# A change to a kernel

A Trainium2 kernel in Tile. Each change is traced through the code before it is run; then its result is given, and at the end why.

## The inputs

From the reference program:

~~~python
kernel_name = 'mk_prb_d1_jaxref_r8_c9dc63'
_drawn_inputs = setup_inputs
def setup_inputs(seed: int=0):
    np.random.seed(seed)
    _w = jnp.asarray
    def _L0_attn_setup():
        import jax, jax.numpy as jnp
        import numpy as np
        HEADS = 16
        SCALE = 8.0
        EPS = 1e-12
        def _l2norm(t):
            n = jnp.sqrt(jnp.sum(t * t, axis=-1, keepdims=True))
            return t / jnp.maximum(n, EPS)
        key = jax.random.key(seed)
        k0, k1, k2, k3, k4 = jax.random.split(key, 5)
        b, n, d = (1, 512, 128)
        w_scale = 1.0 / np.sqrt(d)
        return {'x': jax.random.normal(k0, (b, n, d), dtype=jnp.float32), 'Wq': jax.random.normal(k1, (d, d), dtype=jnp.float32) * w_scale, 'Wk': jax.random.normal(k2, (d, d), dtype=jnp.float32) * w_scale, 'Wv': jax.random.normal(k3, (d, d), dtype=jnp.float32) * w_scale, 'Wo': jax.random.normal(k4, (d, d), dtype=jnp.float32) * w_scale}
    _L0_attn_in = _L0_attn_setup()
    def _L0_ffn_setup():
        import jax, jax.numpy as jnp
        import numpy as np
        B, S, H, M, E, K = (4, 256, 128, 512, 8, 2)
        key = jax.random.key(seed)
        ks = jax.random.split(key, 6)
        x = jax.random.normal(ks[0], (B, S, H), dtype=jnp.float32)
        Wr = jax.random.normal(ks[1], (E, H), dtype=jnp.float32) * (1.0 / np.sqrt(H))
        W1 = jax.random.normal(ks[2], (E, M, H), dtype=jnp.float32) * np.sqrt(2.0 / (H + M))
        b1 = jax.random.normal(ks[3], (E, M), dtype=jnp.float32) * 1e-06
        W2 = jax.random.normal(ks[4], (E, H, M), dtype=jnp.float32) * np.sqrt(2.0 / (H + M))
        b2 = jax.random.normal(ks[5], (E, H), dtype=jnp.float32) * 1e-06
        return {'x': x, 'Wr': Wr, 'W1': W1, 'b1': b1, 'W2': W2, 'b2': b2}
    _L0_ffn_in = _L0_ffn_setup()
    _d = {'L0_attn_x': _L0_attn_in['x'], 'L0_attn_Wq': _L0_attn_in['Wq'], 'L0_attn_Wk': _L0_attn_in['Wk'], 'L0_attn_Wv': _L0_attn_in['Wv'], 'L0_attn_Wo': _L0_attn_in['Wo'], 'L0_ffn_Wr': _L0_ffn_in['Wr'], 'L0_ffn_W1': _L0_ffn_in['W1'], 'L0_ffn_b1': _L0_ffn_in['b1'], 'L0_ffn_W2': _L0_ffn_in['W2'], 'L0_ffn_b2': _L0_ffn_in['b2']}
    _x0 = _d['L0_attn_x']
    _d['L0_attn_x'] = jax.random.normal(jax.random.fold_in(jax.random.key(seed), 1), (16, 512, 128), dtype=_x0.dtype)
    del _x0
    return _d
def setup_inputs(seed=0):
    import zlib
    import numpy as np
    out = dict(_drawn_inputs(seed))
    spreads = {}
    factors = {}
    for name, (base, spread) in spreads.items():
        noise = np.random.default_rng([zlib.crc32(name.encode()), seed]).standard_normal(out[name].shape)
        drawn = base * np.exp(spread * noise) if base else spread * noise
        out[name] = jnp.asarray(drawn.astype(out[name].dtype))
    for name, factor in factors.items():
        out[name] = (out[name] * factor).astype(out[name].dtype)
    return out
~~~

## The kernel

This version passes the check below.

~~~python
from contextlib import ExitStack
from types import SimpleNamespace
import concourse.bass as bass
import concourse.tile as tile
from concourse import mybir
from concourse.bass import ts
from concourse.masks import make_identity
from concourse._compat import with_exitstack
F32 = mybir.dt.float32
I32 = mybir.dt.int32
AF = mybir.ActivationFunctionType
ALU = mybir.AluOpType
AX = mybir.AxisListType
PSUM = bass.MemoryType.PSUM
HEADS = 16
SCALE = 8.0
L2_EPS = 1e-12
LN_EPS = 1e-5
@with_exitstack
def attention_moe_kernel(
    ctx: ExitStack,
    tc: tile.TileContext,
    x: bass.AP,
    wq: bass.AP,
    wk: bass.AP,
    wv: bass.AP,
    wo: bass.AP,
    wrT: bass.AP,
    w1T: bass.AP,
    b1T: bass.AP,
    w2T: bass.AP,
    b2: bass.AP,
    out: bass.AP,
):
    nc = tc.nc
    B, S, D = x.shape
    E = wrT.shape[1]
    M = w1T.shape[2]
    P = 128
    NC = S // P
    NM = M // P
    DH = D // HEADS
    VW = 12
    TB = 32
    NQKV = 3 * D
    NG = 4
    GB = 4
    LAG = 2
    PAIR = 5
    PER = NG // 2 * PAIR
    T = B * S
    NT = B * NC
    BT = 2 * P
    NB = 2 * T // BT + E - 1
    NR = 3
    NFILL = -(-NB * BT // (P * NR))
    SLOTS = NFILL * P * NR
    ROW = D + 4
    FIRST = B - 2
    AHEAD = (FIRST - 1) // 2
    const = ctx.enter_context(tc.tile_pool(name="const", bufs=1))
    keep = ctx.enter_context(tc.tile_pool(name="keep", bufs=1))
    x_sb = []
    def load_x(b):
        t = keep.tile([P, NC, D], F32, tag=f"x{b}", name=f"x{b}")
        nc.sync.dma_start(t, x[b].rearrange("(c p) d -> p c d", p=P))
        x_sb.append(t)
    wall = const.tile([P, NQKV], F32, name="wall")
    wr_sb = const.tile([P, 32], F32, name="wr_sb")
    wo_sb = const.tile([P, D], F32, name="wo_sb")
    b1_sb = const.tile([P, E, NM], F32, name="b1_sb")
    nc.vector.memset(wr_sb, 0.0)
    nc.scalar.dma_start(wr_sb[:, :E], wrT)
    for n, w in enumerate((wq, wk, wv)):
        nc.scalar.dma_start(wall[:, n * D : (n + 1) * D], w)
    nc.scalar.dma_start(wo_sb, wo)
    nc.scalar.dma_start(b1_sb, b1T)
    for b in range(B):
        load_x(b)
    dram = ctx.enter_context(
        tc.tile_pool(name="dram", bufs=1, space=bass.MemoryType.DRAM)
    )
    slots = dram.tile([SLOTS, ROW], F32, name="slots")
    results = dram.tile([2 * T, D], F32, name="results")
    ident = const.tile([P, P], F32, name="ident")
    make_identity(nc, ident)
    hm4 = const.tile([P, NG, P // (NG * DH)], F32, name="hm4")
    nc.gpsimd.memset(hm4, 1.0)
    for sign, base in ((1, 0), (-1, DH - 1)):
        nc.gpsimd.affine_select(
            out=hm4,
            in_=hm4,
            compare_op=ALU.is_ge,
            fill=0.0,
            base=base,
            pattern=[[-sign * DH, NG], [-sign * NG * DH, P // (NG * DH)]],
            channel_multiplier=sign,
        )
    hmask = const.tile([P, NG], F32, name="hmask")
    nc.vector.tensor_reduce(hmask, hm4, AX.X, ALU.add)
    causal = const.tile([P, P], F32, name="causal")
    nc.gpsimd.memset(causal, 1.0)
    nc.gpsimd.affine_select(
        out=causal, in_=causal, compare_op=ALU.is_ge, fill=0.0, base=0,
        pattern=[[1, P]], channel_multiplier=-1,
    )
    tri = const.tile([P, E, E], F32, name="tri")
    nc.gpsimd.memset(tri, 1.0)
    nc.gpsimd.affine_select(
        out=tri,
        in_=tri,
        compare_op=ALU.is_gt,
        fill=0.0,
        base=0,
        pattern=[[1, E], [-1, E]],
        channel_multiplier=0,
    )
    xnT2 = [
        keep.tile([P, 2, S], F32, tag=f"xnT{b}", name=f"xnT{b}") for b in range(0, B, 2)
    ]
    xnT = [xnT2[b // 2][:, b % 2] for b in range(B)]
    pos = keep.tile([P, 2, NT], I32, name="pos")
    bexp = keep.tile([P, NB], F32, name="bexp")
    bexp_i = keep.tile([P, NB], I32, name="bexp_i")
    bias1 = keep.tile([P, NB, NM], F32, name="bias1")
    pool = lambda name, bufs, **kw: ctx.enter_context(
        tc.tile_pool(name=name, bufs=bufs, **kw)
    )
    p1 = pool("p1", 1)
    p2 = pool("p2", 2)
    sm = pool("sm", 2)
    exp_p = pool("exp_p", 4)
    ps_sim = pool("ps_sim", 3, space=PSUM)
    ps_av = pool("ps_av", 1, space=PSUM)
    ps_m = pool("ps_m", 1, space=PSUM)
    av = ps_av.tile([P, S], F32, name="av")
    nc.vector.memset(av, 0.0)
    def misc(name):
        return ps_m.tile([P, 512], F32, tag="misc", name=name)
    def SIM(name):
        return ps_sim.tile([P, 2, S], F32, tag="sim", name=name)[:, 0]
    vaugs = [
        p1.tile([P, NC, HEADS, VW], F32, tag=f"vaug{n}", name=f"vaug{n}") for n in range(2)
    ]
    rctx = ExitStack()
    rs = rctx.enter_context(tc.tile_pool(name="rs", bufs=1))
    rows_all = rs.tile([P, NT, ROW], F32, name="rows")
    rows = [rows_all[:, b * NC : (b + 1) * NC] for b in range(B)]
    lg = rs.tile([P, NT, E], F32, name="lg")
    wsel = rs.tile([P, 2, NT], F32, name="wsel")
    sels = [rs.tile([P, NT, E], F32, tag=f"sel{k}", name=f"sel{k}") for k in range(2)]
    st = rs.tile([P, NT, 6], F32, name="st")
    rstd = rs.tile([P, NT], F32, name="rstd")
    shift = rs.tile([P, NT], F32, name="shift")
    ones = rs.tile([P, P], F32, name="ones")
    upper = rs.tile([P, P], F32, name="upper")
    iota_b = rs.tile([P, NB], F32, name="iota_b")
    steps_bt = rs.tile([P, T // BT], F32, name="steps_bt")
    back_e = rs.tile([P, E], F32, name="back_e")
    def scratch(name, n):
        return rs.tile([P, NB * E], F32, tag="scratch", name=name, bufs=2)[:, :n]
    def stats(b):
        for c in range(NC):
            nc.vector.bn_stats(st[:, b * NC + c], x_sb[b][:, c])
    def newton(y, var, t, steps=3):
        for _ in range(steps):
            nc.vector.tensor_mul(t, y, y)
            nc.vector.tensor_mul(t, t, var)
            nc.vector.scalar_tensor_tensor(y, t, 1.5, y, ALU.add, ALU.mult)
    def guess(y, var):
        nc.vector.tensor_scalar(
            y.bitcast(I32), var.bitcast(I32), -0.5, float(0x5F3759DF), ALU.mult, ALU.add
        )
        nc.vector.tensor_single_scalar(var, var, -0.5, ALU.mult)
    def scales(b0, b1, root):
        cols = slice(b0 * NC, b1 * NC)
        n = (b1 - b0) * NC
        have = {}
        even, odd = st[:, cols, 1], st[:, cols, 4]
        def variance():
            dif = have["dif"] = sm.tile([P, n], F32, tag="dif", name=f"dif{b0}")
            var = have["var"] = sm.tile([P, n], F32, tag="var", name=f"var{b0}")
            nc.vector.tensor_sub(dif, even, odd)
            nc.vector.tensor_mul(var, dif, dif)
            nc.vector.scalar_tensor_tensor(
                var, var, D / 4.0, st[:, cols, 2], ALU.mult, ALU.add
            )
            nc.vector.tensor_add(var, var, st[:, cols, 5])
            nc.vector.tensor_scalar(var, var, 1.0 / D, LN_EPS, ALU.mult, ALU.add)
            if root:
                nc.scalar.activation(var, var, AF.Sqrt)
        def first():
            guess(rstd[:, cols], have["var"])
            newton(rstd[:, cols], have["var"], have["dif"], 1)
        def second():
            newton(rstd[:, cols], have["var"], have["dif"], 2)
        def shifts():
            if root:
                nc.vector.reciprocal(rstd[:, cols], have["var"])
            dif = have["dif"]
            nc.vector.tensor_add(dif, even, odd)
            nc.vector.scalar_tensor_tensor(
                shift[:, cols], dif, -0.5, rstd[:, cols], ALU.mult, ALU.mult
            )
        return [variance, shifts] if root else [variance, first, second, shifts]
    def normalise(b, engines):
        for c, engine in enumerate(engines):
            i = b * NC + c
            to, what = rows[b][:, c, :D], x_sb[b][:, c]
            by, less = rstd[:, i : i + 1], shift[:, i : i + 1]
            if engine is nc.scalar:
                nc.scalar.activation(to, what, AF.Identity, bias=less, scale=by)
            elif engine is nc.vector:
                nc.vector.tensor_scalar(to, what, by, less, ALU.mult, ALU.add)
            else:
                on_pool(nc.gpsimd.tensor_scalar, to, what, by, less, ALU.mult, ALU.add)
    def turn_x(b, bank, copy):
        for c in range(NC):
            nc.tensor.transpose(bank[:, ts(c, P)], rows[b][:, c, :D], ident)
        copy(xnT[b], bank)
    turned = {}
    def logits(b0):
        lt = misc(f"lt{b0}")
        for g in range(GB):
            nc.tensor.matmul(
                lt[32 * g : 32 * g + 32], wr_sb, xnT[b0 + g], start=True, stop=True
            )
        ltT = turned[b0] = scratch(f"ltT{b0}", S)
        nc.vector.tensor_copy(ltT, lt)
    def turn_logits(b0):
        ltT = turned.pop(b0)
        pt = misc(f"lg{b0}")
        for c in range(NC):
            nc.tensor.transpose(pt[:, ts(c, P)], ltT[:, ts(c, P)], ident)
        nc.vector.tensor_copy(
            lg[:, b0 * NC : (b0 + GB) * NC].rearrange("p (g c) e -> p c g e", g=GB),
            pt.rearrange("p (c g w) -> p c g w", g=GB, w=32)[:, :, :, :E],
        )
    def route():
        three = [P, NT, E]
        wide = lambda t: t.unsqueeze(2).to_broadcast(three)
        tops = [rs.tile([P, NT], F32, name=f"mx{k}") for k in range(2)]
        at = rs.tile([P, NT], F32, name="at")
        have = {}
        def per_expert(name):
            return scratch(name, NT * E).rearrange("p (n e) -> p n e", e=E)
        def best(k):
            seen = have["rest"] if k else lg
            nc.vector.tensor_reduce(tops[k], seen, AX.X, ALU.max)
            val = have["val"] = per_expert(f"val{k}")
            nc.vector.tensor_tensor(val, seen, wide(tops[k]), ALU.is_equal)
        def pick(k):
            val = have["val"]
            nc.vector.tensor_mul(val, val, back_e.unsqueeze(1).to_broadcast(three))
            nc.vector.tensor_reduce(at, val, AX.X, ALU.max)
        def mark(k):
            nc.vector.tensor_tensor(sels[k], have["val"], wide(at), ALU.is_equal)
            if not k:
                nc.vector.tensor_scalar(
                    rows_all[:, :, D + 1], at, -1.0, float(E), ALU.mult, ALU.add
                )
                rest = have["rest"] = per_expert("rest")
                nc.vector.scalar_tensor_tensor(
                    rest, sels[0], -3.0e38, lg, ALU.mult, ALU.add
                )
        def weights():
            pr = have["pr"] = per_expert("pr")
            nc.vector.tensor_sub(pr, lg, wide(tops[0]))
            for k in range(2):
                nc.vector.tensor_sub(wsel[:, k], tops[k], tops[0])
        def exps():
            nc.scalar.activation(have["pr"], have["pr"], AF.Exp)
            nc.scalar.activation(wsel, wsel, AF.Exp)
        def shares():
            sums = have["sums"] = rs.tile([P, NT], F32, name="sums")
            each = sums.unsqueeze(1).to_broadcast([P, 2, NT])
            nc.vector.tensor_reduce(sums, have["pr"], AX.X, ALU.add)
            nc.vector.reciprocal(sums, sums)
            nc.vector.tensor_mul(wsel, wsel, each)
        def gates():
            sums = have["sums"]
            nc.vector.tensor_add(sums, wsel[:, 0], wsel[:, 1])
            nc.vector.reciprocal(sums, sums)
            nc.vector.tensor_mul(rows_all[:, :, D + 2], wsel[:, 0], sums)
            nc.vector.tensor_sub(wsel[:, 1], wsel[:, 1], wsel[:, 0])
            nc.vector.tensor_mul(rows_all[:, :, D + 3], wsel[:, 1], sums)
        picks = [lambda f=f, k=k: f(k) for k in range(2) for f in (best, pick, mark)]
        return picks + [weights, exps, shares, gates]
    def place():
        have = {}
        def per_expert(name, n=NT):
            return scratch(name, n * E).rearrange("p (n e) -> p n e", e=E)
        def new(name, shape):
            return rs.tile(shape, F32, tag=name, name=name)
        def taken():
            both = have["both"] = per_expert("both")
            nc.vector.tensor_add(both, sels[0], sels[1])
        def count():
            counted = misc("counted")
            cnt = have["cnt"] = new("cnt", [NT, E])
            for e in range(E):
                nc.tensor.matmul(
                    counted[:NT, e : e + 1], have["both"][:, :, e], ones[:, 0:1],
                    start=True, stop=True,
                )
            nc.vector.tensor_copy(cnt, counted[:NT, :E])
        def total():
            total = misc("total")
            nc.tensor.matmul(total[:, :E], ones[:NT], have["cnt"], start=True, stop=True)
            tot = have["tot"] = new("tot", [P, E])
            nc.vector.tensor_copy(tot, total[:, :E])
        def starts():
            many = T // BT
            more = scratch("more", E * many).rearrange("p (e n) -> p e n", n=many)
            nblk, start, end = (new(n, [P, E]) for n in ("nblk", "start", "end"))
            nc.vector.tensor_tensor(
                more,
                have["tot"].unsqueeze(2).to_broadcast([P, E, many]),
                steps_bt.unsqueeze(1).to_broadcast([P, E, many]),
                ALU.is_gt,
            )
            nc.vector.tensor_reduce(nblk, more, AX.X, ALU.add)
            sq = new("sq", [P, E, E])
            nc.vector.tensor_mul(sq, tri, nblk.unsqueeze(1).to_broadcast([P, E, E]))
            nc.vector.tensor_reduce(start, sq, AX.X, ALU.add)
            nc.vector.tensor_add(end, start, nblk)
            nc.vector.tensor_single_scalar(start, start, float(BT), ALU.mult)
            have.update(start=start, end=end)
        def earlier():
            have["early"] = per_expert("early")[:NT]
            nc.vector.tensor_mul(
                have["early"],
                have["cnt"].unsqueeze(1).to_broadcast([NT, NT, E]),
                upper[:NT, :NT].unsqueeze(2).to_broadcast([NT, NT, E]),
            )
        def slot():
            ahead = misc("ahead").rearrange("p (n e) -> p n e", e=E)
            nc.tensor.matmul(ahead, upper, have["both"], start=True, stop=False)
            nc.tensor.matmul(ahead, ones[:NT], have["early"], start=False, stop=True)
            have["slot"] = per_expert("slot")
            nc.vector.tensor_add(
                have["slot"], ahead,
                have["start"].unsqueeze(1).to_broadcast([P, NT, E]),
            )
        def choose(k):
            mine = per_expert(f"mine{k}")
            at = new("slot_k", [P, NT])
            nc.vector.tensor_mul(mine, have["slot"], sels[k])
            nc.vector.tensor_reduce(at, mine, AX.X, ALU.add)
            nc.vector.tensor_copy(pos[:, k], at)
            if k:
                sends.extend(
                    lambda k=k, i=i: send(k, i) for i in range(NT) for k in range(2)
                )
        def ended():
            past = have["past"] = per_expert("past", NB)
            nc.vector.tensor_tensor(
                past,
                iota_b.unsqueeze(2).to_broadcast([P, NB, E]),
                have["end"].unsqueeze(1).to_broadcast([P, NB, E]),
                ALU.is_ge,
            )
        def owners():
            nc.vector.tensor_reduce(bexp, have["past"], AX.X, ALU.add)
            nc.vector.tensor_scalar_min(bexp, bexp, float(E - 1))
            nc.vector.tensor_copy(bexp_i, bexp)
        def own():
            have["own"] = per_expert("own", NB)
            nc.vector.tensor_tensor(
                have["own"],
                bexp.unsqueeze(2).to_broadcast([P, NB, E]),
                iota_b[:, :E].unsqueeze(1).to_broadcast([P, NB, E]),
                ALU.is_equal,
            )
        def bias(m):
            have["part"] = per_expert(f"part_m{m}", NB)
            nc.vector.tensor_mul(
                have["part"], have["own"],
                b1_sb[:, :, m].unsqueeze(1).to_broadcast([P, NB, E]),
            )
        def biased(m):
            nc.vector.tensor_reduce(bias1[:, :, m], have["part"], AX.X, ALU.add)
        return [
            taken, count, total, starts, earlier, slot, lambda: choose(0), lambda: choose(1)
        ], [ended, owners, own] + [
            lambda f=f, m=m: f(m) for m in range(NM) for f in (bias, biased)
        ]
    sends = []
    issued = [None, []]
    def on_pool(op, *args, sent=False, **kw):
        with ExitStack() as order:
            if issued[0] is not None:
                order.enter_context(tc.issue_after(issued[0].ins))
            if not sent:
                for dma in issued[1]:
                    order.enter_context(tc.issue_after(dma.ins))
            ins = op(*args, **kw)
        if sent:
            issued[1].append(ins)
        else:
            issued[:] = [ins, []]
        return ins
    def send(k, i):
        dma = on_pool(
            nc.gpsimd.indirect_dma_start,
            slots[:, :],
            bass.IndirectOffsetOnAxis(ap=pos[:, k, i : i + 1], axis=0),
            rows[i // NC][:, i % NC],
            None,
            sent=True,
        )
        apart(dma, "sent")
    def apart(ins, group):
        tc.declare_no_dep(ins.ins, group=group, reason="rows of their own")
        tc.add_to_no_dep_group(group, ins.ins)
    W1, W2, W3 = P, 2 * P, 3 * P
    stages, sums_of = [], []
    for r in range(0, NG, 2):
        stages += [
            ((r, 0, 0),), ((r, 1, 0), (r, 3, W3)), ((r, 2, 0), (r + 1, 2, W2)),
            ((r + 1, 0, 0),), ((r + 1, 1, 0), (r + 1, 3, W3)),
        ]
        n = len(stages) - PAIR
        sums_of += [
            ((n, 0),), ((n + 1, 0), (n + 1, 1)), ((n + 2, 0),),
            ((n + 3, 0), (n + 2, 1)), ((n + 4, 0), (n + 4, 1)),
        ]
    live, plan = {}, {}
    ON_DVE = (1, 4, 6, 9)
    def at_stage(t, step):
        plan.setdefault(t, []).append(step)
    def prep(b):
        t0 = PER * b
        s = live[b] = {}
        s["vaug"] = vaugs[b % 2]
        def proj(c, bank=misc):
            if not c:
                s["qkv"] = p2.tile([P, NC, NQKV], F32, tag="qkv", name=f"qkv{b}")
            pp = bank(f"proj{b}_{c}")
            nc.tensor.matmul(
                pp[:, :NQKV], xnT[b][:, ts(c, P)], wall, start=True, stop=True
            )
            nc.scalar.copy(s["qkv"][:, c], pp[:, :NQKV])
        heads = lambda t: t.rearrange("p c (h d) -> p c h d", d=DH)
        def squares(c):
            if not c:
                s["qkn"] = p1.tile([P, NC, 2 * D], F32, tag="qkn", name=f"qkn{b}")
            qk = s["qkv"][:, c, : 2 * D]
            on_pool(nc.gpsimd.tensor_mul, s["qkn"][:, c], qk, qk)
        def values(c):
            on_pool(
                nc.gpsimd.tensor_copy,
                s["vaug"][:, c : c + 2, :, 0:DH],
                heads(s["qkv"][:, c : c + 2, 2 * D : 3 * D]),
            )
        n = NC * 2 * HEADS
        def sums():
            s["ss"] = sm.tile([P, n], F32, tag="ss", name=f"ss{b}", bufs=1)
            nc.vector.tensor_reduce(
                s["ss"].rearrange("p (c h) -> p c h", c=NC), heads(s["qkn"]), AX.X, ALU.add
            )
        def root_now(meanwhile):
            s["rn"] = sm.tile([P, n], F32, tag="rn", name=f"rn{b}", bufs=1)
            nc.vector.tensor_scalar_max(s["ss"], s["ss"], L2_EPS * L2_EPS)
            nc.scalar.activation(s["ss"], s["ss"], AF.Sqrt)
            meanwhile()
            nc.vector.reciprocal(s["rn"], s["ss"])
        def root_start():
            s["rn"] = sm.tile([P, n], F32, tag="rn", name=f"rn{b}", bufs=1)
            nc.vector.tensor_scalar_max(s["ss"], s["ss"], L2_EPS * L2_EPS)
            guess(s["rn"], s["ss"])
        def root_step():
            t = sm.tile([P, n], F32, tag="t", name=f"t{b}")
            newton(s["rn"], s["ss"], t, 1)
        def scale():
            nc.vector.tensor_mul(
                heads(s["qkn"]),
                heads(s["qkv"][:, :, : 2 * D]),
                s["rn"].rearrange("p (c h) -> p c h", c=NC).unsqueeze(3).to_broadcast(
                    [P, NC, 2 * HEADS, DH]
                ),
            )
        def turn_q():
            pt = misc(f"qt{b}")
            for c in range(NC):
                nc.tensor.transpose(pt[:, ts(c, P)], s["qkn"][:, c, :D], ident)
            s["qT"] = p2.tile([P, S], F32, tag="qT", name=f"qT{b}")
            nc.vector.tensor_copy(s["qT"], pt)
        def turn_k(bank=misc):
            pt = bank(f"kt{b}")
            for c in range(NC):
                nc.tensor.transpose(pt[:, ts(c, P)], s["qkn"][:, c, D:], ident)
            s["kr"] = p1.tile([P, S], F32, tag="turned", name=f"kr{b}")
            nc.vector.tensor_copy(s["kr"], pt)
        def alone(r):
            if not r:
                s["kT"] = p2.tile([P, NG, S], F32, tag="kT", name=f"kT{b}")
            nc.vector.tensor_scalar_mul(s["kT"][:, r], s["kr"], hmask[:, r : r + 1])
        if not b:
            return SimpleNamespace(
                proj=proj, squares=squares, values=values, sums=sums, root_now=root_now,
                scale=scale, turn_q=turn_q, turn_k=turn_k, alone=alone,
            )
        times = (-18, -17, -14, -11) if b > 1 else (-11, -11, -10, -9)
        for c, t in enumerate(times):
            at_stage(t0 + t, lambda c=c: proj(c, SIM if t0 + t < 0 and c else misc))
        for t, step in (
            (-11, lambda: squares(0)), (-11, lambda: squares(1)),
            (-10 + (b == 1), lambda: squares(2)), (-9 + (b == 1), lambda: squares(3)),
            (-8, lambda: values(0)),
            (-7, lambda: values(2)), (-7, sums), (-7, root_start), (-7, root_step),
            (-6, root_step), (-5, root_step), (-4, scale), (-3, turn_q), (-2, turn_k),
            (-2, lambda: alone(0)), (-1, lambda: alone(1)), (0, lambda: alone(2)),
            (b != B - 1, lambda: alone(3)),
        ):
            at_stage(t0 + t, step)
    def scores(b, n):
        s = live[b]
        halves = [
            ps_sim.tile([P, 2, S], F32, tag="sim", name=f"sim{b}_{n}_{h}")
            for h in range(2)
        ]
        for r, j, col in stages[n]:
            for g in range(NG):
                group = slice(32 * g, 32 * g + 32)
                nc.tensor.matmul(
                    halves[g // 2][:, g % 2, col : col + (NC - j) * P],
                    s["kT"][group, r, ts(j, P)],
                    s["qT"][group, j * P :],
                    start=True,
                    stop=True,
                )
        ex = s[n] = exp_p.tile([P, NG, S], F32, tag="ex", name=f"ex{b}_{n}")
        for h, half in enumerate(halves):
            nc.scalar.activation(ex[:, 2 * h : 2 * h + 2], half, AF.Exp, scale=SCALE)
        cols = [col for _, _, col in stages[n]]
        step = (cols[-1] - cols[0] or S) // P
        diag = ex.rearrange("p g (j q) -> p g j q", q=P)[:, :, ::step]
        masks.append((diag, n in ON_DVE and not router and b < FIRST, step == 3))
    def mask(diag, on_dve, apart):
        many = diag.shape[2]
        if on_dve:
            nc.vector.tensor_mul(
                diag, diag,
                causal.unsqueeze(1).unsqueeze(1).to_broadcast([P, NG, many, P]),
            )
            return
        apart = apart or many == 1
        for part in [diag[:, :, i] for i in range(many)] if apart else [diag]:
            on_pool(
                nc.gpsimd.affine_select,
                out=part, in_=part, compare_op=ALU.is_ge, fill=0.0, base=0,
                pattern=[[0, NG], [1, P]] if apart else [[0, NG], [0, 2], [1, P]],
                channel_multiplier=-1,
            )
    def weigh(b, n):
        s = live[b]
        last = n % PAIR in (2, 4)
        for i, (m, part) in enumerate(sums_of[n]):
            r, j, col = stages[m][part]
            for g in range(NG):
                nc.tensor.matmul(
                    av[32 * g : 32 * g + VW, j * P :],
                    s["vaug"][:, j, NG * g + r],
                    s[m][:, g, col : col + (NC - j) * P],
                    start=(j == 0),
                    stop=last and i == len(sums_of[n]) - 1,
                )
        if last:
            if not r:
                s["mid"] = p1.tile([P, NG, S], F32, tag="mid", name=f"mid{b}")
            nc.vector.transpose(s["mid"][:, r], av)
    NB32 = S // TB
    def finish(b):
        t0 = PER * b + PER + LAG
        s = live[b]
        cols = lambda t: t.rearrange("p r (c v) -> p r c v", v=TB)
        def product(r0, r1):
            if not r0:
                s["den"] = sm.tile([P, NG, NB32], F32, tag="den", name=f"den{b}", bufs=1)
                s["o"] = p1.tile([P, NB32, NG, DH], F32, tag="o", name=f"o{b}")
            den, mid = s["den"][:, r0:r1], cols(s["mid"])[:, r0:r1]
            nc.vector.reciprocal(den, mid[:, :, :, DH])
            nc.vector.tensor_mul(
                s["o"][:, :, r0:r1],
                mid[:, :, :, :DH].rearrange("p r c d -> p c r d"),
                den.rearrange("p r c -> p c r").unsqueeze(3).to_broadcast(
                    [P, NB32, r1 - r0, DH]
                ),
            )
        def turn():
            s["oT"] = p1.tile([P, S], F32, tag="turned", name=f"oT{b}")
            nc.vector.transpose(s["oT"], s["o"].rearrange("p c r d -> p (c r d)"))
        def wout():
            po = misc(f"po{b}")
            for c in range(NC):
                nc.tensor.matmul(
                    po[:, ts(c, P)], s["oT"][:, ts(c, P)], wo_sb, start=True, stop=True
                )
            xb = x_sb[b].rearrange("p c d -> p (c d)")
            nc.vector.tensor_add(xb, po, xb)
            store(b)
            if b == B - 1:
                stored.pop(b)()
            del live[b]
        if b == B - 1:
            at_stage(t0 - PAIR, lambda: product(0, 2))
            at_stage(t0 - 1, lambda: product(2, NG))
        else:
            at_stage(t0 - 1, lambda: product(0, NG))
        for n, step in ((0, turn), (2, wout)):
            at_stage(t0 + n, step)
        if b >= FIRST:
            late.append((0, b))
    ep, late = {}, []
    def fetch(i):
        e = nc.sync.value_load(bexp_i[0:1, i : i + 1], min_val=0, max_val=E - 1)
        xg = ep["w_p"].tile([P, 2, ROW], F32, tag="xg", name=f"xg{i}")
        both = xnT2[i % AHEAD]
        w1, w2 = both[:, 0], both[:, 1].rearrange("p (m d) -> p m d", d=D)
        bb = ep["w_p"].tile([P, D], F32, tag="bb", name=f"bb{i}")
        nc.sync.dma_start(
            xg, slots[i * BT : (i + 1) * BT].rearrange("(c p) w -> p c w", p=P)
        )
        nc.sync.dma_start(w1, w1T[:, bass.ds(e, 1)].rearrange("p a m -> p (a m)"))
        nc.sync.dma_start(
            both[:, 1], w2T[:, bass.ds(e, 1)].rearrange("p a m d -> p (a m d)")
        )
        nc.sync.dma_start(bb, b2[bass.ds(e, 1)].to_broadcast([P, D]))
        return dict(xg=xg, w1=w1, w2=w2, bb=bb)
    def turn_rows(i, s):
        pt = misc(f"xgt{i}")
        for c in range(2):
            nc.tensor.transpose(pt[:, ts(c, P)], s["xg"][:, c, :D], ident)
        s["xgT"] = ep["g_p"].tile([P, BT], F32, tag="xgT", name=f"xgT{i}")
        nc.vector.tensor_copy(s["xgT"], pt[:, :BT])
        s["to"] = ep["y_p"].tile([P, 2], I32, tag="to", name=f"to{i}")
        nc.vector.scalar_tensor_tensor(
            s["to"], s["xg"][:, :, D + 1], bexp[:, i : i + 1], s["xg"][:, :, D],
            ALU.not_equal, ALU.add,
        )
        s["gate"] = ep["y_p"].tile([P, 2], F32, tag="gate", name=f"gate{i}")
        nc.vector.scalar_tensor_tensor(
            s["gate"], s["xg"][:, :, D + 1], bexp[:, i : i + 1], s["xg"][:, :, D + 3],
            ALU.not_equal, ALU.mult,
        )
        nc.vector.tensor_add(s["gate"], s["gate"], s["xg"][:, :, D + 2])
    def hidden(i, s):
        half = ps_sim.tile([P, 2, S], F32, tag="sim", name=f"ph{i}")
        ph = half.rearrange("p a (b s) -> p (a b) s", s=BT)
        for m in range(NM):
            nc.tensor.matmul(ph[:, m], s["w1"][:, ts(m, P)], s["xgT"], start=True, stop=True)
        s["gT"] = ep["g_p"].tile([P, NM, BT], F32, tag="gT", name=f"gT{i}")
        for m in range(NM):
            nc.scalar.activation(
                s["gT"][:, m], ph[:, m], AF.Gelu, bias=bias1[:, i, m : m + 1]
            )
    def mix(i, s):
        py = av.rearrange("p (c d) -> p c d", d=D)
        for c in range(2):
            for m in range(NM):
                nc.tensor.matmul(
                    py[:, c], s["gT"][:, m, ts(c, P)], s["w2"][:, m],
                    start=(m == 0), stop=(m == NM - 1),
                )
        y = ep["y_p"].tile([P, 2, D], F32, tag="y", name=f"y{i}")
        nc.vector.tensor_add(
            y, py[:, :2], s["bb"].unsqueeze(1).to_broadcast([P, 2, D])
        )
        nc.vector.tensor_mul(y, y, s["gate"].unsqueeze(2).to_broadcast([P, 2, D]))
        for c in range(2):
            apart(
                on_pool(
                    nc.gpsimd.indirect_dma_start,
                    results[:, :],
                    bass.IndirectOffsetOnAxis(ap=s["to"][:, c : c + 1], axis=0),
                    y[:, c],
                    None,
                    bounds_check=2 * T - 1,
                    oob_is_err=False,
                    sent=True,
                ),
                "results",
            )
    got = []
    def first_blocks():
        for name, bufs in (("w_p", AHEAD), ("g_p", 2), ("y_p", 6)):
            ep[name] = ctx.enter_context(tc.tile_pool(name=name, bufs=bufs))
        for i in range(AHEAD - 1):
            got.append(fetch(i))
        turn_rows(0, got[0])
    def experts():
        for i in range(NB):
            hidden(i, got[i])
            if i == NB - 1:
                scores(FIRST, 0)
                pending.append((FIRST, 0))
            else:
                turn_rows(i + 1, got[i + 1])
            if i < LAG:
                weigh(*pending.pop(0))
            else:
                mix(i - 1, got[i - 1])
            if i == LAG - 1:
                for n in range(LAG - 1):
                    mix(n, got[n])
            if i % 5 == 4 and i // 5 <= PER:
                for step in plan.pop(PER * FIRST + i // 5, []):
                    step()
            n = i + AHEAD - 1
            if n < NB:
                got.append(fetch(n))
        mix(NB - 1, got[NB - 1])
        late[:0] = [(PER * FIRST + 6, n) for n in range(FIRST)]
        bring(0)
        bring(1)
    brought = {}
    def bring(b):
        yt = ep["g_p"].tile([P, NC, 2, D], F32, tag="yt", name=f"yt{b}", bufs=3)
        nc.sync.dma_start(
            yt,
            results[2 * S * b : 2 * S * (b + 1)].rearrange(
                "(c p k) d -> p c k d", p=P, k=2
            ),
        )
        brought[b] = yt
    ready, stored = set(), {}
    def combine(b):
        if b + 2 < B:
            bring(b + 2)
        yt = brought.pop(b)
        for k in range(2):
            nc.vector.tensor_add(x_sb[b], x_sb[b], yt[:, :, k])
        store(b)
        for n in list(stored)[: 0 if b < PAIR else 1 if b + 2 < B else 4]:
            stored.pop(n)()
    def store(b):
        if b in ready:
            stored[b] = lambda: nc.sync.dma_start(
                out[b].rearrange("(c p) d -> p c d", p=P), x_sb[b]
            )
        ready.add(b)
    ctx.enter_context(
        tc.manual_schedule(
            engines={
                mybir.EngineType.PE, mybir.EngineType.SP,
                mybir.EngineType.DVE, mybir.EngineType.Activation,
            }
        )
    )
    nc.gpsimd.memset(ones, 1.0)
    nc.gpsimd.affine_select(
        out=upper, in_=ones, compare_op=ALU.is_gt, fill=0.0, base=0,
        pattern=[[1, P]], channel_multiplier=-1,
    )
    count_up = scratch("count_up", NT + NB + T // BT + E).bitcast(I32)
    first = 0
    for to, base, step, per_partition in (
        (rows_all[:, :, D], 0, 2 * P, 2), (iota_b, 0, 1, 0), (steps_bt, 0, BT, 0),
        (back_e, E, -1, 0),
    ):
        n = to.shape[1]
        count = count_up[:, first : first + n]
        nc.gpsimd.iota(
            count, pattern=[[step, n]], base=base, channel_multiplier=per_partition
        )
        nc.vector.tensor_copy(to, count)
        first += n
    spare = lg.rearrange("p n e -> p (n e)")
    nc.vector.memset(spare, 0.0)
    def keep_busy(n):
        for _ in range(n):
            nc.tensor.matmul(misc("idle"), spare[:, :P], spare, start=True, stop=True)
    keep_busy(4)
    stats(0)
    for step in scales(0, 1, True):
        step()
    fill = scratch("fill", NR * ROW).rearrange("p (r w) -> p r w", w=ROW)
    nc.gpsimd.memset(fill, 0.0)
    nc.gpsimd.memset(fill[:, :, D : D + 1], float(2 * T))
    for k in range(NFILL):
        nc.sync.dma_start(
            slots[k * P * NR : (k + 1) * P * NR].rearrange("(p r) w -> p r w", r=NR),
            fill,
        )
    for t in vaugs:
        nc.gpsimd.memset(t, 0.0)
        nc.gpsimd.memset(t[:, :, :, DH : DH + 1], 1.0)
    ACT, POOL, DVE = nc.scalar, nc.gpsimd, nc.vector
    zero = prep(0)
    normalise(0, (ACT, ACT, DVE, DVE))
    turn_x(0, SIM("xnt0"), nc.scalar.copy)
    for b in range(1, 4):
        stats(b)
    variance, shifts = scales(1, 4, True)
    for c in range(NC):
        zero.proj(c, SIM if c else misc)
        zero.squares(c)
        if c == 1:
            variance()
            stats(4)
            shifts()
    keep_busy(2)
    normalise(1, (ACT,) * NC)
    stats(5)
    stats(6)
    zero.values(0)
    zero.values(2)
    normalise(3, (POOL,) * NC)
    zero.sums()
    zero.root_now(lambda: stats(7))
    turn_x(1, SIM("xnt1"), nc.scalar.copy)
    keep_busy(2)
    normalise(2, (ACT,) * NC)
    turn_x(2, SIM("xnt2"), nc.scalar.copy)
    zero.scale()
    variance, shifts = scales(4, 8, True)
    variance()
    nc.scalar.activation(hm4[:, 0, 0:1], hm4[:, 0, 0:1], AF.Exp)
    keep_busy(1)
    zero.turn_q()
    zero.turn_k(SIM)
    zero.alone(0)
    zero.alone(1)
    shifts()
    normalise(4, (POOL,) * NC)
    for t in range(3):
        at_stage(t, lambda t=t: normalise(5 + t, (ACT, POOL, POOL, POOL)))
    at_stage(0, lambda: zero.alone(2))
    at_stage(1, lambda: zero.alone(3))
    def turn(b):
        turn_x(b, misc(f"xnt{b}"), nc.vector.tensor_copy)
    side = [
        lambda step=step, b=b: step(b)
        for step, b in (
            (turn, 3), (turn, 4), (turn, 5), (turn, 6), (turn, 7), (logits, 0),
            (turn_logits, 0), (logits, 4), (turn_logits, 4), (turn, 8), (turn, 9),
            (turn, 10), (turn, 11), (logits, 8), (turn_logits, 8), (turn, 12), (turn, 13),
            (turn, 14), (turn, 15), (logits, 12), (turn_logits, 12),
        )
    ]
    variance, first, second, shifts = scales(8, B, False)
    feed = [
        [lambda b=b: stats(b) for b in range(8, 11)],
        [lambda b=b: stats(b) for b in range(11, 14)],
        [lambda b=b: stats(b) for b in range(14, B)] + [variance], [], [first],
        [second, shifts],
    ] + [[lambda b=b: normalise(b, (ACT, POOL, POOL, POOL))] for b in range(8, B)]
    for t, steps in enumerate(feed):
        for step in steps:
            at_stage(t, step)
    (places, later) = place()
    routing = route() + places
    router = []
    for t, steps in (
        (20, (0,)), (22, (1,)), (25, (2,)), (26, (3,)), (27, (4, 5)), (28, (6,)),
        (29, (7, 10)), (30, (8, 11)), (32, (9, 12)), (35, (13,)), (36, (14,)), (37, (15,)),
        (38, (16,)), (39, (17,)),
    ):
        router += [(t, routing[n]) for n in steps]
    assert len(router) == len(routing)
    pending, masks = [], []
    def stage(t, b, n):
        due_masks = masks[:]
        del masks[:]
        if b is not None:
            for _ in range(2 if t % PER in (1, 5, 8) else 1):
                if sends:
                    sends.pop(0)()
            if (b, n) != (FIRST, 0):
                scores(b, n)
                pending.append((b, n))
        if side:
            side.pop(0)()
        for args in due_masks:
            mask(*args)
        if b is None or len(pending) > LAG:
            weigh(*pending.pop(0))
        due(t)
    def due(t):
        for step in plan.pop(t, []):
            step()
        while router and router[0][0] <= t:
            assert not side
            router.pop(0)[1]()
        if later and not router and t % PER in (2, 7, 8, 9):
            later.pop(0)()
        for _ in range(2 if t % PAIR == 3 else t % PER != 1):
            if late and late[0][0] <= t:
                combine(late.pop(0)[1])
    prep(1)
    for step in plan.pop(-1):
        step()
    for b in range(B):
        if b + 2 < B:
            prep(b + 2)
        finish(b)
        if b == FIRST:
            while sends:
                sends.pop(0)()
            rctx.close()
            for args in masks:
                mask(*args)
            del masks[:]
            first_blocks()
            experts()
        for n in range(PER):
            stage(PER * b + n, b, n)
    t = PER * B
    while pending:
        stage(t, None, None)
        t += 1
    while plan or late:
        due(t)
        t += 1
def kernel(**inputs):
    import numpy as np
    import concourse.bacc as bacc
    from concourse.bass_utils import run_bass_kernel_spmd
    P = 128
    w1 = np.asarray(inputs["L0_ffn_W1"])
    w2 = np.asarray(inputs["L0_ffn_W2"])
    b1 = np.asarray(inputs["L0_ffn_b1"])
    E, M, D = w1.shape
    laid_out = {
        "x": inputs["L0_attn_x"],
        "wq": inputs["L0_attn_Wq"],
        "wk": inputs["L0_attn_Wk"],
        "wv": inputs["L0_attn_Wv"],
        "wo": inputs["L0_attn_Wo"],
        "wrT": np.asarray(inputs["L0_ffn_Wr"]).T,
        "w1T": w1.transpose(2, 0, 1),
        "b1T": b1.reshape(E, M // P, P).transpose(2, 0, 1),
        "w2T": w2.reshape(E, D, M // P, P).transpose(3, 0, 2, 1),
        "b2": inputs["L0_ffn_b2"],
    }
    nc = bacc.Bacc("TRN2", target_bir_lowering=False, num_devices=1)
    arrays, args = {}, []
    for name, a in laid_out.items():
        a = np.ascontiguousarray(a)
        arrays[f"in_{name}_dram"] = a
        args.append(
            nc.dram_tensor(
                f"in_{name}_dram", a.shape, mybir.dt.from_np(a.dtype), kind="ExternalInput"
            ).ap()
        )
    shape = np.asarray(inputs["L0_attn_x"]).shape
    args.append(nc.dram_tensor("out_0_dram", shape, F32, kind="ExternalOutput").ap())
    with tile.TileContext(nc) as tc:
        attention_moe_kernel(tc, *args)
    r = run_bass_kernel_spmd(nc, [arrays], core_ids=[0])
    return r.results[0]["out_0_dram"]
~~~

## The check

Each version is built for the chip and then run in the instruction-level simulator with its race detector on. The run must end, and the outputs must be finite and agree with the reference within bounds. A version can fail by a data race, a semaphore race, a deadlock, NaN or inf, wrong values, a read of memory that it has not written, or a refusal by the build. The simulator fills memory that was never written with NaN and refuses most reads of bytes that still belong to an earlier tile. Tile gives a tile its slot at its first write; tiles of one tag take their slots in the order in which the code first writes them, while other ready work may be reordered; a deadlock over slots is found when the kernel is built.

## Change 1, to the kernel above

~~~diff
--- before.py
+++ after.py
@@ -162,7 +162,7 @@
     def stats(b):
         for c in range(NC):
             nc.vector.bn_stats(st[:, b * NC + c], x_sb[b][:, c])
-    def newton(y, var, t, steps=3):
+    def newton(y, var, t, steps):
         for _ in range(steps):
             nc.vector.tensor_mul(t, y, y)
             nc.vector.tensor_mul(t, t, var)
@@ -171,7 +171,12 @@
         nc.vector.tensor_scalar(
             y.bitcast(I32), var.bitcast(I32), -0.5, float(0x5F3759DF), ALU.mult, ALU.add
         )
+    def by_log(y, var):
+        nc.scalar.activation(y, var, AF.Ln)
+        nc.scalar.activation(y, y, AF.Exp, scale=-0.5)
+    def refine(y, var, t, steps):
         nc.vector.tensor_single_scalar(var, var, -0.5, ALU.mult)
+        newton(y, var, t, steps)
     def scales(b0, b1, root):
         cols = slice(b0 * NC, b1 * NC)
         n = (b1 - b0) * NC
@@ -189,20 +194,19 @@
             nc.vector.tensor_scalar(var, var, 1.0 / D, LN_EPS, ALU.mult, ALU.add)
             if root:
                 nc.scalar.activation(var, var, AF.Sqrt)
-        def first():
-            guess(rstd[:, cols], have["var"])
-            newton(rstd[:, cols], have["var"], have["dif"], 1)
-        def second():
-            newton(rstd[:, cols], have["var"], have["dif"], 2)
+            else:
+                by_log(rstd[:, cols], var)
         def shifts():
+            dif = have["dif"]
             if root:
                 nc.vector.reciprocal(rstd[:, cols], have["var"])
-            dif = have["dif"]
+            else:
+                refine(rstd[:, cols], have["var"], dif, 1)
             nc.vector.tensor_add(dif, even, odd)
             nc.vector.scalar_tensor_tensor(
                 shift[:, cols], dif, -0.5, rstd[:, cols], ALU.mult, ALU.mult
             )
-        return [variance, shifts] if root else [variance, first, second, shifts]
+        return variance, shifts
     def normalise(b, engines):
         for c, engine in enumerate(engines):
             i = b * NC + c
@@ -459,19 +463,18 @@
             nc.vector.tensor_reduce(
                 s["ss"].rearrange("p (c h) -> p c h", c=NC), heads(s["qkn"]), AX.X, ALU.add
             )
+            nc.vector.tensor_scalar_max(s["ss"], s["ss"], L2_EPS * L2_EPS)
         def root_now(meanwhile):
             s["rn"] = sm.tile([P, n], F32, tag="rn", name=f"rn{b}", bufs=1)
-            nc.vector.tensor_scalar_max(s["ss"], s["ss"], L2_EPS * L2_EPS)
             nc.scalar.activation(s["ss"], s["ss"], AF.Sqrt)
             meanwhile()
             nc.vector.reciprocal(s["rn"], s["ss"])
-        def root_start():
+        def root():
             s["rn"] = sm.tile([P, n], F32, tag="rn", name=f"rn{b}", bufs=1)
-            nc.vector.tensor_scalar_max(s["ss"], s["ss"], L2_EPS * L2_EPS)
-            guess(s["rn"], s["ss"])
+            (by_log if b < B - 1 else guess)(s["rn"], s["ss"])
         def root_step():
             t = sm.tile([P, n], F32, tag="t", name=f"t{b}")
-            newton(s["rn"], s["ss"], t, 1)
+            refine(s["rn"], s["ss"], t, 1 if b < B - 1 else 3)
         def scale():
             nc.vector.tensor_mul(
                 heads(s["qkn"]),
@@ -508,8 +511,8 @@
             (-11, lambda: squares(0)), (-11, lambda: squares(1)),
             (-10 + (b == 1), lambda: squares(2)), (-9 + (b == 1), lambda: squares(3)),
             (-8, lambda: values(0)),
-            (-7, lambda: values(2)), (-7, sums), (-7, root_start), (-7, root_step),
-            (-6, root_step), (-5, root_step), (-4, scale), (-3, turn_q), (-2, turn_k),
+            (-7, lambda: values(2)), (-7, sums), (-6, root),
+            (-5, root_step), (-4, scale), (-3, turn_q), (-2, turn_k),
             (-2, lambda: alone(0)), (-1, lambda: alone(1)), (0, lambda: alone(2)),
             (b != B - 1, lambda: alone(3)),
         ):
@@ -816,7 +819,9 @@
     zero.scale()
     variance, shifts = scales(4, 8, True)
     variance()
-    nc.scalar.activation(hm4[:, 0, 0:1], hm4[:, 0, 0:1], AF.Exp)
+    nc.scalar.add_instruction(
+        mybir.InstLoadActFuncSet(name=nc.get_next_instruction_name(), act_func_set_id=6)
+    )
     keep_busy(1)
     zero.turn_q()
     zero.turn_k(SIM)
@@ -839,12 +844,12 @@
             (turn, 14), (turn, 15), (logits, 12), (turn_logits, 12),
         )
     ]
-    variance, first, second, shifts = scales(8, B, False)
+    variance, shifts = scales(8, B, False)
     feed = [
         [lambda b=b: stats(b) for b in range(8, 11)],
         [lambda b=b: stats(b) for b in range(11, 14)],
-        [lambda b=b: stats(b) for b in range(14, B)] + [variance], [], [first],
-        [second, shifts],
+        [lambda b=b: stats(b) for b in range(14, B)] + [variance], [], [],
+        [shifts],
     ] + [[lambda b=b: normalise(b, (ACT, POOL, POOL, POOL))] for b in range(8, B)]
     for t, steps in enumerate(feed):
         for step in steps:
@@ -853,9 +858,9 @@
     routing = route() + places
     router = []
     for t, steps in (
-        (20, (0,)), (22, (1,)), (25, (2,)), (26, (3,)), (27, (4, 5)), (28, (6,)),
-        (29, (7, 10)), (30, (8, 11)), (32, (9, 12)), (35, (13,)), (36, (14,)), (37, (15,)),
-        (38, (16,)), (39, (17,)),
+        (20, (0,)), (22, (1,)), (23, (2,)), (24, (3,)), (27, (4,)), (28, (5, 10)),
+        (30, (6, 11)), (31, (12, 7)), (32, (13,)), (33, (14,)), (34, (8,)), (35, (15,)),
+        (36, (16,)), (37, (9,)), (38, (17,)),
     ):
         router += [(t, routing[n]) for n in steps]
     assert len(router) == len(routing)
@@ -883,7 +888,7 @@
         while router and router[0][0] <= t:
             assert not side
             router.pop(0)[1]()
-        if later and not router and t % PER in (2, 7, 8, 9):
+        if later and not router and t % PER in (3, 4, 8, 9):
             later.pop(0)()
         for _ in range(2 if t % PAIR == 3 else t % PER != 1):
             if late and late[0][0] <= t:
~~~

### Trace

1. The hunks in order.
   - `newton` loses its default step count.
   - `guess` loses the `-0.5` multiply. New `by_log` runs `Ln` then `Exp` on ScalarE, and new `refine` multiplies `var` by -0.5 and runs `newton`.
   - `scales` drops `first` and `second`, and touches `rstd`, and `dif` and `var` in pool `sm`.
   - `sums` takes over the `tensor_scalar_max`. `root` replaces `root_start`, and `root_step` carries 1 or 3 steps (`ss`, `rn`, `t`).
   - Plan times: `root` at -6, one `root_step` at -5.
   - The warm-up `Exp` on `hm4` becomes an `InstLoadActFuncSet` with id 6.
   - `feed` drops the scales steps `first` and `second`.
   - The `router` table is reordered (pool `rs`, tag `scratch`, the `misc` bank, `wsel`, `rows_all`).
   - `later` runs at t % 10 in (3, 4, 8, 9).

2. Is the -0.5 applied exactly once? In `by_log`, y = exp(-0.5·ln var) reads the unscaled `var`. `refine` then makes `var` = -0.5·var, and `newton` computes y·(1.5 - 0.5·var·y²). For b = 15, `guess` is followed by one `refine` with 3 steps, which is the old total. Once per path, so the values are right.

3. Are operands defined and legal? `s["ss"]` is written by `tensor_reduce` and clamped in `sums` at -7, and `root` reads it at -6. The clamp floor is 1e-24, a normal fp32 number, so `Ln` is finite. For batch 0, `zero.sums()` clamps before `root_now`. All operands are SBUF fp32. No fault here.

4. Do the `scales(8, B, False)` tiles survive? `var` and `dif` (tags of pool `sm`, bufs 2) are written at t = 2 and read in `shifts` at t = 5. The only other users are the three earlier calls. The call for 4..8 finishes its `shifts()` before stage 0. `normalise(8)` is at t = 6, after `shifts`. In order.

5. Does the added load instruction disturb data? It names no tile. Its neighbours are the `Sqrt` of `variance` and the later copies and `Exp`. The Trainium skill ("ScalarE: Activation LUTs") says that one shipped set holds both exp and ln and that cheap functions are in every set. Whether id 6 is that set is not printed. The result does not rest on it in what is shown.

6. Number the routing list. `route()` gives 0 best0, 1 pick0, 2 mark0, 3 best1, 4 pick1, 5 mark1, 6 weights, 7 exps, 8 shares, 9 gates. `place()` gives 10 taken, 11 count, 12 total, 13 starts, 14 earlier, 15 slot, 16 choose0, 17 choose1. The new order is 0, 1, 2, 3, 4, 5, 10, 6, 11, 12, 7, 13, 14, 8, 15, 16, 9, 17, which is 18 entries, so the assert holds.

7. Do data dependencies survive that order? `taken` (10) needs `sels[1]` from 5: yes. `weights` needs `tops[1]` from 3: yes. `shares` needs `exps`: 7 before 8. `slot` needs `start` (13), `both` (10) and `early` (14): all earlier. `gates` (9) writes `rows_all[:, :, D + 2]` and `D + 3` at t = 37, and sends are only created in 17 at t = 38. Every value exists before its reader.

8. What of the slots? `scratch` hands out `rs.tile([P, NB * E], F32, tag="scratch", name=name, bufs=2)`, so every scratch tile shares two slots. Lifetimes:
   - `val0`: 0 to mid-2. `rest`: end of 2 to 3. `val1`: 3 to 5.
   - `both`: written in 10, read in 11 and finally in 15 by `nc.tensor.matmul(ahead, upper, have["both"], ...)`.
   - `pr`: written in 6, activated in 7, last read in 8 by `nc.vector.tensor_reduce(sums, have["pr"], AX.X, ALU.add)`.
   - `more`: written and reduced in 13. `early`: 14 to 15. `slot`: 15 to 17.

9. Walk the first trips. At t = 20, `val0` takes slot A. At t = 23, mark0 reads `val0` for the last time, then `rest` takes B. At t = 24, `val1` takes A, and `rest` is read for the last time by the same step. At t = 28, mark1 ends `val1`, and `taken` writes `both` into a free slot. At t = 30, `weights` writes `pr` into the other one. Two slots, two live tiles, no conflict yet.

10. Middle trips. At t = 31, total and exps allocate no scratch. At t = 32, `starts` makes `more` and its first write is the `ALU.is_gt` `tensor_tensor` on VectorE. Is either slot free? `both` is still to be read at t = 35 and `pr` at t = 34 in `shares`. Neither tile can be released, so `more` needs a third slot that does not exist.

11. Could `shares` go first? Its reduce of `pr` is a VectorE instruction written after the `is_gt`. `tc.manual_schedule` lists `mybir.EngineType.DVE`, along with PE, SP and Activation, so VectorE keeps the written order. The other holder, `both`, is released only by a PE matmul that also reads `early` and `start`. `start` comes from `more` itself, and `early` is another scratch tile queued behind `more`. Both ways out pass through the blocked write, so this is a cycle.

12. Test the same reasoning on the old table: 6 at 28, 7 and 10 at 29, 8 and 11 at 30, 9 and 12 at 32, 13 at 35. `pr` dies at t = 30, five stages before `more`, leaving `both` plus one free slot. At 14, `both` and `early` fill two. At 15 the matmuls end both before `slot` is first written. The old table needs at most two, so the count agrees with the passing kernel.

13. Remaining places. `side` has 21 entries and stage 20 pops the last before `due(20)`, so `assert not side` holds. `later` has 11 steps and starts at t = 38, far before t = 140. Its scratch tiles `past`, `own` and `part` are at most two live. `misc` tiles of count, total and slot are each copied out inside their own step. These close.

14. Weighing. The arithmetic and the new activations hold on the printed lines, and the unseen meaning of set id 6 is only a small doubt. The slot cycle at `more` is certain on every schedule, because VectorE order is fixed and both holders are released only later. Since a deadlock over slots is found when the kernel is built, it should be met before any value is computed: the forecast is a deadlock, between `more` waiting for a `scratch` slot and `shares` queued behind it.

Verdict before the run: it deadlocks (chance of passing: 4 in 100).

### Result

The version deadlocked.

~~~text
DeadlockException: Deadlock detected!
Tile more_1516 (needed by I-1520, InstTensorTensor from kernel.py::320) is waiting for a slot of tag 'scratch' of pool 'rs' (bufs=2); all of that tag's slots are held by both_1391, pr_1440.
If the tiles on a line above must be live at the same time, raise bufs= for their tag or give some of them another tag.
  line 954, in kernel: with tile.TileContext(nc) as tc:
~~~

## Trying a fix

Steps 10 and 11 found this fault: `more_1516`, needed by I-1520, finds both `scratch` slots of pool `rs` held by `both_1391` and `pr_1440`. The repair must run `shares` (entry 8) before `starts` (13); reordering the table needs no third slot.

~~~diff
--- before.py
+++ after.py
@@ -860,5 +860,5 @@
     for t, steps in (
         (20, (0,)), (22, (1,)), (23, (2,)), (24, (3,)), (27, (4,)), (28, (5, 10)),
-        (30, (6, 11)), (31, (12, 7)), (32, (13,)), (33, (14,)), (34, (8,)), (35, (15,)),
+            (30, (6, 11)), (31, (12, 7)), (32, (8,)), (33, (13,)), (34, (14,)), (35, (15,)),
         (36, (16,)), (37, (9,)), (38, (17,)),
     ):
~~~

`shares` now reads `pr` for the last time at t = 32, so `more` at 33 has a slot beside `both`, and `early` at 34 takes one after `more` is reduced. Entry 7 still precedes 8, 13 and 14 precede 15, and all 18 entries remain. No tile grows. What the deadlock may have hidden is the value side, namely the `Ln` and `Exp` roots and set id 6; those look sound, so a pass is likely. Chance of passing: 88 in 100.

The patched version passed the check.

The pass confirms that the slot cycle is gone and that the change's other hunks hold together; it does not prove each alone, and the patched version was not run on a chip. The patch cures the fault: `shares` moves from t = 34 to t = 32, and `starts` and `earlier` each run one stage later. "The repair must run `shares`" is too strong: `bufs=3` on `scratch`, or a tag of its own for `pr`, would also break the cycle if space allows.

## Why change 1 failed

The rule comes from the code (`bufs=2`, fixed VectorE order) and the check's text on slots: a tile's first write cannot wait for a read written after it on the same engine.

The matmul on `both` is no way out either, though it reads only `upper` and `both`. PE order is fixed too, and at t = 35 `weigh` comes before `due(35)`: its matmuls overwrite `av`, which the `nc.vector.transpose` of t = 34 must read first, and that transpose is written after `more`.

Before the change, `shares` ran at t = 30 and `starts` at t = 35, so `pr` was gone first.

On a chip. The build stops while the instructions are being ordered, so no program exists and nothing reaches a chip.

The trace in hindsight. The cause was found: step 10 names the two holders. One step is false. Step 11 says that `both` is released only by "a PE matmul that also reads `early` and `start`". The matmul that reads `both` takes only `upper` and `both`; the second matmul reads `early`, and `start` is read by the VectorE `tensor_add`. The hold on `both` therefore runs through PE order and the VectorE transpose of `av`, not through those operands. The doubt of step 5 over `act_func_set_id=6` is settled for this check: the patched version keeps that line and passed.

To carry over. When steps that share a tag are reordered under a manual schedule, list first write and last read of each tile in the new order and count those live at each new first write, the new tile included. Where the count passes `bufs`, ask whether the last read of any holder can still run without that first write, by engine order and by data. Include readers that moved later, such as `shares` here, and first writes that moved earlier, such as that of `more`.
